# A change to a kernel

A Trainium2 kernel in raw Bass. Each change is traced through the code before it is run; then its result is given, and at the end why.

## The inputs

From the reference program:

~~~python
kernel_name = 'mk_hybrid_d1_jaxref_r8_0af0e0'
~~~

The reference program's inputs, by name, type and shape:

~~~text
L0_attn_a_x: float32 [2, 2048, 128]
L0_attn_a_w_a: float32 [128, 128]
L0_attn_a_w_x: float32 [128, 128]
L0_attn_a_w_out: float32 [128, 64]
L0_attn_a_mat_v_real: float32 [64, 64]
L0_attn_a_mat_v_imag: float32 [64, 64]
L0_attn_a_last_hidden_real: float32 [64]
L0_attn_a_last_hidden_imag: float32 [64]
L0_attn_b_W_qkv: float32 [384, 128]
L0_attn_b_W_out: float32 [128, 128]
L0_ffn_norm_weight: float32 [128]
L0_ffn_router_weight: float32 [16, 128]
L0_ffn_router_bias: float32 [16]
L0_ffn_fc1_weight: float32 [16, 512, 128]
L0_ffn_fc1_bias: float32 [16, 512]
L0_ffn_fc2_weight: float32 [16, 128, 512]
L0_ffn_fc2_bias: float32 [16, 128]
~~~

## The kernel

This version passes the check below. Parts that the changes do not touch are left out, as marked.

~~~python
from contextlib import ExitStack
import concourse.bass as bass
from concourse import mybir
F32 = mybir.dt.float32
BF16 = mybir.dt.bfloat16
F16 = mybir.dt.float16
I32 = mybir.dt.int32
U32 = mybir.dt.uint32
ALU = mybir.AluOpType
ACT = mybir.ActivationFunctionType
AX = mybir.AxisListType
P = 128
EPS = 1e-5
class Count:
    def __init__(self, engine, sem):
        self.engine, self.sem, self.n = engine, sem, 0
    def did(self, instruction):
        instruction.then_inc(self.sem, 1)
        self.n += 1
    def settle(self):
        self.engine.wait_ge(self.sem, self.n)
    def step(self, instruction):
        self.did(instruction)
        self.settle()
def build(nc, x, wa, wx, wo, vr, vi, vrT, viT, h0r, h0i, wqkvT, woutT, nw, rwT, rb, f1T, f1b, f2T, f2b, out):
    NB, LT, D = x.shape
    INNER = vr.shape[0]
    NTOK = NB * LT
    NT = NTOK // P
    TPG = 4
    NG = NT // TPG
    GW = TPG * P
    NK = LT // GW
    LEVELS = LT.bit_length() - 1
    NE = rwT.shape[1]
    NF = f1T.shape[2]
    FT = NF // P
    CAP = NTOK // NE
    TW = D + NE
    NCH = P // NE
    FIRST = 4
    tab = [nc.dram_tensor(f"tab{f}", [NTOK, TW], F32).ap() for f in range(2)]
    acc = [nc.dram_tensor(f"acc{i}", [NTOK, D], F32).ap() for i in range(2)]
    outf = out.rearrange("b t d -> (b t) d")
    cntd = [nc.dram_tensor(f"cntd{f}", [P, GW], F32).ap() for f in range(2)]
    with ExitStack() as ctx:
        def sb(name, shape, dt=F32):
            return ctx.enter_context(nc.sbuf_tensor(name, shape, dt))
        def sem(name):
            return ctx.enter_context(nc.semaphore(name))
        ps = ctx.enter_context(nc.psum_tensor("ps", [P, 8, GW], F32))
        xs = sb("xs", [P, NT, D])
# ... lines 53 to 55 left out
        ident = sb("ident", [P, P])
        ones = sb("ones", [P, P])
        bst = sb("bst", [P, NT, 6])
# ... lines 59 to 62 left out
        VV = sb("VV", [INNER, 4, INNER])
        RT = sb("RT", [P, P])
        Rm = sb("Rm", [P, P])
        XX = sb("XX", [P, 2, P])
        Zm = sb("Zm", [P, P])
        BD = sb("BD", [P, 3, P])
# ... lines 69 to 71 left out
        def carve(n):
            off[0] += n
            return arena[:, off[0] - n:off[0]]
        av = carve(2 * LT).rearrange("p (c t) -> p c t", c=2)
        lev = carve(2 * LT).rearrange("p (c t) -> p c t", c=2)
        SS = carve(2 * LT).rearrange("p (c t) -> p c t", c=2)
        cI = SS[:, 0, 0:10 * P].rearrange("p (i d) -> p i d", i=10)
        XN = [[lev[:, 0, 1024:1536], lev[:, 0, 0:512], SS[:, 0, 1280:1792], SS[:, 1, 768:1280]],
              [lev[:, 1, 1024:1536], lev[:, 1, 0:512], SS[:, 1, 256:768], SS[:, 1, 1280:1792]]]
        XN = [[tiles.rearrange("p (t d) -> p t d", d=D) for tiles in row] for row in XN]
        PX = SS[:, 1, 0:2 * P].rearrange("p (i d) -> p i d", i=2)
        XC = carve(2 * (LT + 1)).rearrange("p (c t) -> p c t", c=2)
# ... lines 84 to 88 left out
        xrows = xs[:, :, :].rearrange("p (b j) d -> p b j d", b=NB)
        MB = tbf[:, 3600:3600 + 3 * 2 * D].rearrange("p (i b d) -> p i b d", i=3, b=NB)
# ... lines 91 to 102 left out
        same = sb("same", [P, P], F16)
        before = sb("before", [P, P], F16)
# ... lines 105 to 118 left out
        L = carve(GW)
# ... lines 120 to 131 left out
        RX = 8
        AHEAD = (RX - 1, RX - 2)
        XE = carve(RX * 2 * TW).rearrange("p (r h w) -> p r h w", r=RX, h=2)
# ... lines 135 to 142 left out
        HD = 8
        NH = D // HD
# ... lines 145 to 148 left out
        HW = GW // 2
# ... lines 150 to 152 left out
        VR = carve(HD * GW).rearrange("p (i t) -> p i t", i=HD)
# ... lines 154 to 160 left out
        RS = tbf[:, HD * GW:(HD + 1) * GW]
        QS = tbf[:, 0:HD * GW].rearrange("p (i t) -> p i t", i=HD)
        wb_in = sem("wb_in")
        ND = 7
        NORMED = (0, NG, NG + ND, 2 * NG + ND)
# ... lines 166 to 173 left out
        BY_POOL = (2, 4, 6, 7)
        def even_slot(i):
            return 2 + BY_POOL.index(i) if i in BY_POOL else sum(j not in BY_POOL for j in range(i)) % 2
        kn = ps[:, 3, :]
        def sums_of(r):
            return slice(HW * r + 1, HW * r + HW + 1)
        def last_of(r):
            return slice(HW * r + HW, HW * r + HW + 1)
        def sums_for(j, r):
            a = ring[:, j, HW * r:HW * r + HW + 1]
            return bass.AP(a.tensor, a.offset, [list(a.ap[0]), [1, HW], [1, 2]])
        def by_pairs(v):
            return v.rearrange("p (m t) -> p m t", t=2)
# ... lines 187 to 200 left out
        HALF_NG = NG // 2
# ... lines 202 to 207 left out
        NR = 32
        BITS = 10
        SPLIT = NR - 2
        DCOL = 5 * GW // 8
        NCOUNT = NR + 2
# ... lines 213 to 222 left out
        u_ready, u_used, s_ready = sem("u_ready"), sem("u_used"), sem("s_ready")
        lev_ready, raw_ready = sem("lev_ready"), sem("raw_ready")
        ao_ready, x1_ready = sem("ao_ready"), sem("x1_ready")
        PAIRS = (3.9,) * 8 + (3.4, 2.2)
        SLOPES = (3.9, 3.4, 2.2)
        N_PAIR, N_LAST = len(PAIRS), 2
        UNITS = [(i, part) for i in range(N_PAIR) for part in ("form", "square", "apply")]
        UNITS += [(i, part) for i in range(N_PAIR, N_PAIR + N_LAST) for part in ("form", "apply")]
        AT_ROOT, AT_FIRST, AT_STEP = 8, 12, 6
        BY_BLOCK = 2
        TOP = 6
        NTOP = LT >> TOP
        STRIDES = [1 << j for j in range(NTOP.bit_length() - 1)]
# ... lines 236 to 241 left out
        def level_done(lv):
            return (NK - 1) * BY_BLOCK + lv
        U_CHUNKS = [(0, GW // 2), (GW // 2, GW // 2)] + [(k * GW, GW) for k in range(1, NK)]
        block = ctx.enter_context(nc.Block())
        NSP = 3
        NACT = 3
        def store_gates(queue, f, q):
            queue.wait_ge(tab_ready, f + 1)
            queue.dma_start(tab[f][q * 1024:(q + 1) * 1024, D:TW].rearrange("(t p) w -> p t w", p=P), tb[:, 8 * q:8 * q + 8, D:TW]
                            ).then_inc(tab_stored, 16)
        def spread_counts(queue, f, c, done):
            queue.dma_start(csg[c * NE:(c + 1) * NE, :].rearrange("q (e t) -> q e t", e=NE),
                            cntd[f][c * NE:(c + 1) * NE, :].rearrange("e (q t) -> q e t", q=NE)).then_inc(done, 16)
        def load_x(queue, g):
            b, k = divmod(g, NK)
            queue.dma_start(xs[:, g * TPG:(g + 1) * TPG, :],
                            x[b, k * GW:(k + 1) * GW, :].rearrange("(t p) d -> p t d", p=P)).then_inc(x_in[g], 16)
        @block.sync
        def _(sp):
# ... lines 261 to 266 left out
            for b in range(NB):
                sp.dma_start(XC[64 * b:64 * b + 64, 0, 0:1], h0r).then_inc(h0_in, 16)
                sp.dma_start(XC[64 * b:64 * b + 64, 1, 0:1], h0i).then_inc(h0_in, 16)
            for i in range(4):
                sp.dma_start(VV[:, i, :], vr if i < 2 else vi).then_inc(wo_in, 16)
            sp.wait_ge(consts, 2)
            for b in range(NB):
                sp.dma_start(MB[64 * b:64 * b + 64, 2, b, :], wo).then_inc(wo_in, 16)
            sp.dma_start(nwc[:, :], nw).then_inc(fb_in, 16)
            sp.dma_start(b1[:, :, :], f1b).then_inc(fb_in, 16)
# ... lines 277 to 290 left out
            def feed(f):
                sp.wait_ge(x1_ready if f == 0 else x3_ready, NG)
                sp.dma_start(b2[:, :, :], f2b.partition_broadcast(P)).then_inc(b2_in, 16)
                for g in range(NG):
                    sp.dma_start((outf if f else acc[0])[g * GW:(g + 1) * GW, :].rearrange("(t p) w -> p t w", p=P),
                                 xs[:, g * TPG:(g + 1) * TPG, :]).then_inc(base_in, 16)
                sp.wait_ge(normed, NORMED[1 + 2 * f] + ND)
                sp.wait_ge(normed_pool, (NG - ND) * (f + 1))
                for q in range(4):
                    sp.dma_start(tab[f][q * 1024:(q + 1) * 1024, 0:D].rearrange("(t p) w -> p t w", p=P), tb[:, 8 * q:8 * q + 8, 0:D]
                                 ).then_inc(tab_stored, 16)
                sp.wait_ge(cnt_ready, f + 1)
                sp.dma_start(cntd[f][:, :], cnt).then_inc(cnt_stored, 16)
                sp.wait_ge(cnt_stored, 16 * (f + 1))
                for c in range(NSP):
                    spread_counts(sp, f, c, seg_in)
                store_gates(sp, f, 0)
                store_gates(sp, f, 1)
                if f:
                    sp.wait_ge(base_in, 16 * NG * 2)
                    sp.wait_ge(out_scattered, 32 * NE)
                    return
                sp.wait_ge(scattered[0], 32 * NE // 2)
                for g in range(NG):
                    sp.dma_start(xs[:, g * TPG:(g + 1) * TPG, :], acc[0][g * GW:(g + 1) * GW, :].rearrange("(t p) w -> p t w", p=P)
                                 ).then_inc(acc_in[g], 16)
                sp.wait_ge(scattered[1], 32 * NE // 2)
                for g in range(NG):
                    sp.dma_start(acc1[:, g * TPG:(g + 1) * TPG, :], acc[1][g * GW:(g + 1) * GW, :].rearrange("(t p) w -> p t w", p=P)
                                 ).then_inc(acc_in[g], 16)
            feed(0)
            for n in range(NG):
                sp.wait_ge(v_kept, n + 1)
                for i in range(HD):
# ... lines 325 to 327 left out
                    rows = vT[e * NH:(e + 1) * NH, n % 2, :]
                    sp.dma_start(VR[:, i, :], rows.rearrange("h (a t) -> h a t", a=1).to_broadcast([NH, HD, GW])).then_inc(vr_in[i], 16)
            feed(1)
        @block.gpsimd
        def _(pool):
            G = Count(pool, gstep)
# ... lines 334 to 370 left out
            def level(even, odd, B, n):
                t1 = scratch[:, 0:2 * n].rearrange("p (c t) -> p c t", c=2)
                t2 = scratch[:, 2 * n:4 * n].rearrange("p (c t) -> p c t", c=2)
                G.did(pool.tensor_tensor(t1, odd[:, 0:1, :].to_broadcast([P, 2, n]), even, ALU.mult))
                G.step(pool.tensor_tensor(t2, odd[:, 1:2, :].to_broadcast([P, 2, n]), even, ALU.mult))
                G.did(pool.tensor_tensor(B[:, 0, :], t1[:, 0, :], t2[:, 1, :], ALU.subtract))
                pool.tensor_tensor(B[:, 1, :], t1[:, 1, :], t2[:, 0, :], ALU.add).then_inc(lev_ready, 1)
                G.settle()
            for k in range(NK):
# ... lines 380 to 383 left out
                A = av[:, :, k * GW:(k + 1) * GW]
                for i in range(BY_BLOCK):
                    n = GW >> (i + 1)
                    B = lev[:, :, lv_at[i + 1] + k * n:lv_at[i + 1] + (k + 1) * n]
                    level(A[:, :, 0::2], A[:, :, 1::2], B, n)
                    pool.wait_ge(lev_ready, k * BY_BLOCK + i + 1)
                    A = B
            for lv in range(BY_BLOCK + 1, TOP + 1):
                n = LT >> lv
                A = lev[:, :, lv_at[lv - 1]:lv_at[lv - 1] + 2 * n]
                level(A[:, :, 0::2], A[:, :, 1::2], lev[:, :, lv_at[lv]:lv_at[lv] + n], n)
                pool.wait_ge(lev_ready, level_done(lv))
            for j, d in enumerate(STRIDES[:-1]):
                A = over_top[j]
                level(A[:, :, d:NTOP - d], A[:, :, 2 * d:NTOP], over_top[j + 1][:, :, 2 * d:NTOP], NTOP - 2 * d)
                pool.wait_ge(lev_ready, level_done(TOP + j + 1))
            def feed(f):
                pool.wait_ge(zeroed, 16 * NG)
                pool.wait_ge(normed, NORMED[1 + 2 * f] + 1)
                pool.tensor_copy(ident16, ident[:, :]).then_inc(ident16_ready, 1)
                for g in range(ND, NG):
                    for j in range(g * TPG, (g + 1) * TPG):
# ... lines 406 to 425 left out
                def gather(s):
                    e, h = divmod(s, 2)
                    if s == 0:
                        pool.wait_ge(idx_ready, 2 * f + 1)
                    elif s == 2 * FIRST:
                        pool.wait_ge(idx_ready, 2 * f + 2)
                    if e >= RX and h == 0:
                        pool.wait_ge(y_ready, f * NE + e - RX + 1)
                    i = h * NE + e
                    pool.indirect_dma_start(out=XE[:, e % RX, h, :], out_offset=None, in_=tab[f],
                                            in_offset=bass.IndirectOffsetOnAxis(ap=idx[:, i:i + 1], axis=0)
                                            ).then_inc(xe_in[e % RX], 16)
# ... lines 438 to 465 left out
                if f:
                    return
                for g in range(1, NG, 2):
                    t = slice(g * TPG, (g + 1) * TPG)
                    pool.wait_ge(acc_in[g], 32)
                    pool.tensor_tensor(xs[:, t, :], xs[:, t, :], acc1[:, t, :], ALU.add).then_inc(x_ready_pool, 1)
            feed(0)
            for n in range(NG):
# ... lines 474 to 508 left out
        def _(act):
# ... lines 510 to 513 left out
            act.wait_ge(consts, 1)
            nc.scalar.activation(s_rt[:, 0:1], ident[:, 0:1], ACT.Sqrt)
            act.wait_ge(inv_in, 16 * 8)
            nc.scalar.activation(Zm[:, :], Rm[:, :], ACT.Square, accum_out=nrm[:, 0:1]).then_inc(nw_sq, 1)
            def root(run):
                act.wait_ge(vp_ready, run + 1)
                nc.scalar.activation(s_rt, s_vp, ACT.Sqrt).then_inc(root_ready, 1)
            def keep_xT(run, n, g):
                act.wait_ge(transposed, run * NG + n + 1)
                nc.scalar.activation(xT[:, g * GW:(g + 1) * GW], ps[:, 7, :], ACT.Copy).then_inc(xT_ready, 1)
# ... lines 524 to 544 left out
            def roots(k):
                act.wait_ge(mag_ready, k + 1)
                if k >= 1:
                    act.wait_ge(proj_used, k)
                nc.scalar.activation(rt2, mag, ACT.Sqrt).then_inc(rooted, 1)
            for b in range(NB):
                inverse(AT_FIRST - 1 + b)
                keep_xT(0, b, b * NK)
            for k in range(NK):
                at = AT_FIRST + AT_STEP * k
                if k >= 1:
                    roots(k - 1)
                for i, raw in enumerate((av[:, :, k * GW:(k + 1) * GW], XC[:, :, 1 + k * GW:1 + (k + 1) * GW])):
                    act.wait_ge(projected, 2 * k + i + 1)
                    nc.scalar.activation(raw, ps[:, 2 * i:2 * i + 2, :], ACT.Copy).then_inc(raw_ready, 1)
                    inverse(at + 2 * i + 1)
                    if k + 1 < NK:
                        keep_xT(0, 2 * (k + 1) + i, i * NK + k + 1)
                    act.wait_ge(raw_ready, 2 * k + i + 1)
                    last = nc.scalar.activation(sq[:, 2 * i:2 * i + 2, :], raw, ACT.Square)
                    if i == 1:
                        last.then_inc(squared, 1)
                    inverse(at + 2 * i + 2)
                inverse(at + 6)
            roots(NK - 1)
            inverse(len(UNITS))
            act.wait_ge(nw_newT, N_PAIR + N_LAST + 1)
            lo_, hi_ = slice(0, 64), slice(64, 128)
            for to, frm, scale in ((BD[lo_, 0, lo_], XX[lo_, 1, lo_], 1.0), (BD[hi_, 0, hi_], XX[hi_, 1, hi_], 1.0),
                                   (BD[lo_, 1, lo_], XX[lo_, 1, hi_], 1.0), (BD[hi_, 1, hi_], XX[hi_, 1, lo_], -1.0),
                                   (BD[lo_, 2, lo_], XX[lo_, 1, hi_], -1.0), (BD[hi_, 2, hi_], XX[hi_, 1, lo_], 1.0)):
                last = nc.scalar.activation(to, frm, ACT.Copy, scale=scale)
            last.then_inc(bd_ready, 1)
            act.wait_ge(mt_prod, 1)
            for b, r in enumerate((lo_, hi_)):
                nc.scalar.activation(MB[r, 0, b, :], ps[r, 7, 0:D], ACT.Copy)
                last = nc.scalar.activation(MB[r, 1, b, :], ps[r, 7, D:2 * D], ACT.Copy, scale=-1.0)
            last.then_inc(mt_ready, 1)
            for n in range(2 * NK):
                act.wait_ge(ao_ready, n + 1)
                nc.scalar.activation(xrows[:, :, 2 * n:2 * n + 2, :], ps[:, n, :].rearrange("p (t b d) -> p b t d", t=2, b=NB),
                                     ACT.Copy).then_inc(x1_ready, 1)
            def feed(f):
                run = 1 + 2 * f
                root(run)
                act.wait_ge(fb_in, 16 * (2 + NCH))
                for n in range(NG):
                    act.wait_ge(transposed, run * NG + n + 1)
                    nc.scalar.activation(xT[:, n * GW:(n + 1) * GW], ps[:, 6 + n % 2, :], ACT.Copy, scale=nwc[:, 0:1]
                                         ).then_inc(xT_ready, 1)
                act.wait_ge(exp_in, f + 1)
                nc.scalar.activation(exs, exs, ACT.Exp).then_inc(exped, 1)
                act.wait_ge(even_ready, f + 1)
                with act.Fori(0, SPLIT, BITS) as r:
                    for j in range(BITS):
                        act.wait_ge(cand_ready, r + (j + 1 + f * NR))
                        with nc.allow_low_precision(reason="sums of signs up to 256 are exact"):
                            nc.scalar.activation(eq[:, DCOL:GW], even[:, DCOL:GW], ACT.Sign, bias=tk[:, 0:1], scale=-1.0,
                                                 accum_out=sg[:, 0:1]).then_inc(signed, 1)
                if f == 0:
                    act.wait_ge(wb_in, 32)
                    act.wait_ge(consts, 4)
                    nc.scalar.activation(WV.rearrange("p (e h) -> p e h", e=HD), wqkv[:, 2, :].rearrange("p (h e) -> p e h", h=NH), ACT.Copy)
                    nc.scalar.activation(spread_heads.rearrange("p (e h) -> p e h", e=HD),
                                         sel[:, 0:1, 0:NH].to_broadcast([P, HD, NH]), ACT.Copy).then_inc(wv_ready, 1)
                act.wait_ge(cnt_stored, 16 * (f + 1))
                for c in range(NSP, NSP + NACT):
                    spread_counts(act, f, c, seg_in_act)
                store_gates(act, f, 2)
                store_gates(act, f, 3)
                act.wait_ge(seg_diff, f + 1)
                nc.scalar.activation(cd16.rearrange("p (e t) -> p e t", e=NE)[:, :, 0:31],
                                     ps[:, 3, :].rearrange("p (e t) -> p e t", e=NE)[:, :, 0:31], ACT.Copy).then_inc(cd_ready, 1)
                for e in range(NE):
                    n = f * NE + e
                    act.wait_ge(h_prod, n + 1)
                    if n >= 2:
                        act.wait_ge(y_prod, n - 1)
                    for t in range(FT):
                        last = nc.scalar.activation(hT[:, e % 2, t, :],
                                                    ps[:, 2 * (e % 2) + t // 2, (t % 2) * CAP:(t % 2 + 1) * CAP],
                                                    ACT.Gelu, bias=b1[:, e, t:t + 1])
                    last.then_inc(h_ready, 1)
            feed(0)
            root(2)
            def norm(n):
                if n >= 2:
                    act.wait_ge(transposed, 2 * NG + n - 1)
                for t in range(TPG):
                    j = n * TPG + t
                    last = nc.scalar.activation(stage[:, (n % 2) * TPG + t, :], xs[:, j, :], ACT.Identity,
                                                scale=s_r[:, j:j + 1], bias=s_d[:, j:j + 1])
                last.then_inc(normed, 1)
            act.wait_ge(shift_ready, 1)
            def exp_min(prod, bank, ex, ready, neg, exped, n):
                act.wait_ge(prod, n + 1)
                if n >= 1:
                    act.wait_ge(ready, n)
                nc.scalar.activation(ex, ps[:, bank, :], ACT.Relu, scale=-1.0).then_inc(neg, 1)
                act.wait_ge(neg, n + 1)
                nc.scalar.activation(ex, ex, ACT.Exp, scale=-1.0).then_inc(exped, 1)
            def spread(n):
                act.wait_ge(rden_ready, n + 1)
                if n >= 2:
                    act.wait_ge(rep_prod, n - 1)
                nc.scalar.activation(rd[:, n % 2, :, :, :],
                                     rden.rearrange("p (t a h) -> p t a h", t=TPG, a=1).to_broadcast([P, TPG, HD, NH]), ACT.Copy
                                     ).then_inc(rd_ready, 1)
            def keep_spread(n):
                act.wait_ge(rep_prod, n + 1)
                if n >= 1:
                    act.wait_ge(on_ready, n)
                nc.scalar.activation(RS, ps[:, 7, :], ACT.Copy).then_inc(rs_ready, 1)
            def keep_v(n):
                act.wait_ge(v_prod, n + 1)
                if n >= 2:
                    act.wait_ge(state_ready, (n - 1) * HD)
                    act.wait_ge(own_ready, n - 1)
                nc.scalar.activation(vT[:, n % 2, :], ps[:, 2, :], ACT.Copy).then_inc(v_kept, 1)
            def keep_k_even(n):
                act.wait_ge(k_ready, n + 1)
                if n >= 2:
                    act.wait_ge(kv_even_ready, len(BY_POOL) * (n - 1))
                    act.wait_ge(z_ready, n - 1)
                nc.scalar.activation(k_even[:, n % 2, :], kn[:, 0::2], ACT.Copy).then_inc(k_even_ready, 1)
# ... lines 670 to 688 left out
        def _(pe):
            pe.wait_ge(consts, 1)
            def transposes(run, n, tiles):
                if run % 2 and n >= ND:
                    pe.wait_ge(normed_pool, (run // 2) * (NG - ND) + n - ND + 1)
                else:
                    pe.wait_ge(normed, NORMED[run] + n + 1)
                bank = 6 + n % 2 if run else 7
                if run * NG + n >= (2 if run else 1):
                    pe.wait_ge(xT_ready, run * NG + n - (1 if run else 0))
                for t in range(TPG):
                    last = nc.tensor.transpose(ps[:, bank, t * P:(t + 1) * P], tiles(t), ident[:, :])
                last.then_inc(transposed, 1)
            pe.wait_ge(nw_sq, 1)
# ... lines 703 to 705 left out
            def inverse(upto):
                while done[0] < min(upto, len(UNITS)):
# ... lines 708 to 710 left out
                    if part == "form":
                        nc.tensor.matmul(ps[:, 6, 0:P], ident[:, :], cI[:, c if pair else 9, :], start=True, stop=False)
                        pe.wait_ge(nw_new, i + 1)
                        nc.tensor.matmul(ps[:, 6, 0:P], RT[:, :], XX[:, 0, :], start=False, stop=True).then_inc(nw_Y, 1)
                    elif part == "square":
                        pe.wait_ge(nw_newT, i + 1)
                        nc.tensor.matmul(ps[:, 4, 0:P], ident[:, :], cI[:, 3 + c, :], start=True, stop=False, skip_group_check=True)
                        nc.tensor.matmul(ps[:, 4, P:2 * P], cI[:, 6 + c, :], XX[:, 1, :], start=False, stop=False,
                                         skip_group_check=True)
                        pe.wait_ge(nw_Z, i + 1)
                        nc.tensor.matmul(ps[:, 4, 0:P], Zm[:, :], Zm[:, :], start=False, stop=False, skip_group_check=True)
                        nc.tensor.matmul(ps[:, 4, P:2 * P], Zm[:, :], XX[:, 1, :], start=False, stop=True,
                                         skip_group_check=True).then_inc(nw_mid, 1)
                    else:
                        if pair:
# ... lines 726 to 733 left out
                    done[0] += 1
            for b in range(NB):
                inverse(AT_FIRST - 1 + b)
                transposes(0, b, lambda t: XN[b][0][:, t, :])
            pe.wait_ge(wab_in, 32)
            for k in range(NK):
                at = AT_FIRST + AT_STEP * k
                pe.wait_ge(xT_ready, 2 * k + 2)
                for i in range(2):
                    if k >= 1:
                        pe.wait_ge(raw_ready, 2 * (k - 1) + i + 1)
                    for q in (2 * i, 2 * i + 1):
                        for b in range(NB):
                            last = nc.tensor.matmul(ps[64 * b:64 * b + 64, q, :], waT[:, q, :],
                                                    xT[:, (b * NK + k) * GW:(b * NK + k + 1) * GW], start=True, stop=True)
                    last.then_inc(projected, 1)
                    inverse(at + 2 * i + 1)
                    if k + 1 < NK:
                        transposes(0, 2 * (k + 1) + i, lambda t: XN[i][k + 1][:, t, :])
                    inverse(at + 2 * i + 2)
                inverse(at + 6)
            pe.wait_ge(wo_in, 16 * (2 + 4))
            pe.wait_ge(xT_ready, NG)
            nc.tensor.matmul(ps[:, 7, 0:D], VV[:, 0:2, :].rearrange("p a b -> p (a b)"), MB[0:64, 2, 0, :], start=True, stop=True)
            nc.tensor.matmul(ps[:, 7, D:2 * D], VV[:, 2:4, :].rearrange("p a b -> p (a b)"), MB[0:64, 2, 0, :],
                             start=True, stop=True).then_inc(mt_prod, 1)
            inverse(len(UNITS))
            pe.wait_ge(bd_ready, 1)
            pe.wait_ge(h0_in, 16 * 4)
            for c, (t0, w) in enumerate(U_CHUNKS):
                bank = 4 + 2 * (c % 2)
                if c == 1:
                    pe.wait_ge(mt_ready, 1)
                if c >= 2:
                    pe.wait_ge(u_used, c - 1)
                pe.wait_ge(proj_used, (t0 + w - 1) // GW + 1)
                xr, xi = XC[:, 0, t0:t0 + w], XC[:, 1, t0:t0 + w]
                nc.tensor.matmul(ps[:, bank, 0:w], BD[:, 0, :], xr, start=True, stop=False)
                nc.tensor.matmul(ps[:, bank, 0:w], BD[:, 2, :], xi, start=False, stop=True)
                nc.tensor.matmul(ps[:, bank + 1, 0:w], BD[:, 1, :], xr, start=True, stop=False)
                nc.tensor.matmul(ps[:, bank + 1, 0:w], BD[:, 0, :], xi, start=False, stop=True).then_inc(u_ready, 1)
            pe.wait_ge(u_used, len(U_CHUNKS))
            pe.wait_ge(raw_ready, 2 * NK)
            def way_out(n, t, i, lhs):
                return nc.tensor.matmul(ps[:, n, t * 2 * D:(t + 1) * 2 * D], lhs, MB[:, i, :, :].rearrange("p b d -> p (b d)"),
                                        start=(i == 2 and t == 0), stop=(i == 1), skip_group_check=True)
            for n in range(2 * NK):
                for t in range(2):
                    at = (2 * n + t) * P + 1
                    way_out(n, t, 2, XC[:, 0, at:at + P])
                    nc.tensor.matmul(ps[:, n, t * 2 * D:(t + 1) * 2 * D], ident[:, :], xrows[:, :, 2 * n + t, :],
                                     start=False, stop=False, skip_group_check=True)
            for n in range(2 * NK):
                pe.wait_ge(s_ready, n // 2 + 1)
                for t in range(2):
                    at = (2 * n + t) * P
                    for i in range(2):
                        last = way_out(n, t, i, SS[:, i, at:at + P])
                last.then_inc(ao_ready, 1)
            def feed(f):
                run = 1 + 2 * f
                for n in range(NG):
                    transposes(run, n, lambda t: tb[:, n * TPG + t, 0:D])
                pe.wait_ge(router_in, 32)
                pe.wait_ge(xT_ready, run * NG + NG)
                for i in range(2):
                    for c in range(4):
                        g = 2 * c + i
                        last = nc.tensor.matmul(ps[32 * c:32 * c + 32, 0, :], rwp[:, i, :], xT[:, g * GW:(g + 1) * GW],
                                                start=(i == 0), stop=(i == 1), skip_group_check=True)
                last.then_inc(logit_prod, 1)
                pe.wait_ge(logit_ready, f + 1)
                for q in range(TPG):
                    last = nc.tensor.transpose(ps[:, 1, q * P:(q + 1) * P], L[:, q * P:(q + 1) * P], ident[:, :])
                last.then_inc(logit_T, 1)
                def total(k):
                    if k == 0:
                        pe.wait_ge(counted, f * NCOUNT + 1)
                    else:
                        pe.wait_ge(cand_ready, k + f * NR)
                    nc.tensor.matmul(ps[:, 2, 0:1], big[:, :], cf[:, 1:2], start=True, stop=False)
                    pe.wait_ge(counted, k + (f * NCOUNT + 1))
                    nc.tensor.matmul(ps[:, 2, 0:1], big[:, :], cf[:, 0:1], start=False, stop=True).then_inc(totalled, 1)
                def total_of_both(k):
                    pe.wait_ge(cand_ready, k + f * NR)
                    nc.tensor.matmul(ps[:, 2, 0:1], big[:, :], cf[:, 2:3], start=True, stop=False)
                    pe.wait_ge(counted, k + (f * NCOUNT + 1))
                    nc.tensor.matmul(ps[:, 2, 0:1], big[:, :], cf[:, 0:1], start=False, stop=False)
                    pe.wait_ge(signed, k + f * SPLIT)
                    nc.tensor.matmul(ps[:, 2, 0:1], half_less[:, :], sg[:, 0:1], start=False, stop=True).then_inc(totalled, 1)
# ... lines 824 to 853 left out
                def turn(e):
                    n = f * NE + e
                    pe.wait_ge(xe_in[e % RX], 32 * (f * NE // RX + e // RX + 1))
                    if n >= 2:
                        pe.wait_ge(xeT_ready, n - 1)
                    for h in range(2):
                        last = nc.tensor.transpose(ps[:, 4 + e % 2, h * P:(h + 1) * P],
                                                   XE[:, e % RX, h, 0:D], ident[:, :])
                    last.then_inc(xe_T, 1)
                turn(0)
# ... lines 864 to 888 left out
            def to_xT(m):
                pe.wait_ge(normed, NORMED[2] + m + 1)
                pe.wait_ge(x_ready, HALF_NG)
                pe.wait_ge(x_ready_pool, HALF_NG)
                if m >= 1:
                    pe.wait_ge(k_ready, m)
                for t in range(TPG):
                    last = nc.tensor.transpose(ps[:, 5, t * P:(t + 1) * P], stage[:, (m % 2) * TPG + t, :], ident[:, :])
                last.then_inc(transposed, 1)
            def project_q(m):
                pe.wait_ge(xT_ready, 2 * NG + m + 1)
                if m >= 1:
                    pe.wait_ge(q_ready, m)
                if m >= 2:
                    pe.wait_ge(rden_ready, m - 1)
                nc.tensor.matmul(ps[:, 6, :], wqkv[:, 0, :], xT[:, m * GW:(m + 1) * GW], start=True, stop=True).then_inc(q_prod, 1)
            def project_k(m):
                nc.tensor.matmul(ps[:, 5, :], wqkv[:, 1, :], xT[:, m * GW:(m + 1) * GW], start=True, stop=True).then_inc(k_prod, 1)
            def project_v(m):
                pe.wait_ge(xT_ready, 2 * NG + m + 1)
                if m == 0:
                    pe.wait_ge(wv_ready, 1)
                else:
                    pe.wait_ge(own_ready, m)
                nc.tensor.matmul(ps[:, 2, :], WV, xT[:, m * GW:(m + 1) * GW], start=True, stop=True).then_inc(v_prod, 1)
            def sum_own(n):
                pe.wait_ge(qk_ready, n + 1)
                pe.wait_ge(v_kept, n + 1)
                nc.tensor.matmul(ps[:, 2, 0:HW], spread_heads, qk[:, n % 2, :], start=True, stop=True).then_inc(own_sum, 1)
            def numerator_own(n):
                pe.wait_ge(own_ready, n + 1)
                nc.tensor.matmul(ps[:, 4, 0::2], ident[:, :], own[:, n % 2, :], start=False, stop=False, skip_group_check=True)
            def numerator(n, i):
                pe.wait_ge(qs_ready, n * HD + 4 * i + 4)
                if i == 0 and n >= 1:
                    pe.wait_ge(on_ready, n)
                for j in range(4):
                    last = nc.tensor.matmul(ps[32 * j:32 * j + 32, 4, :], sel[:, i, :], QS[:, 4 * i + j, :],
                                            start=(i == 0), stop=(i == 1), skip_group_check=True)
                last.then_inc(num_prod, 1)
            def denominator(n):
                pe.wait_ge(qz_ready, n + 1)
                if n + 1 < NG:
                    pe.wait_ge(q_ready, n + 2)
                for t in range(TPG):
                    last = nc.tensor.matmul(ps[:, 6, t * NH:(t + 1) * NH], Zc[:, n % 2, t * P:(t + 1) * P], sel[:, 0, 0:NH],
                                            start=True, stop=True)
                last.then_inc(den_prod, 1)
            def spread_reciprocals(n):
                pe.wait_ge(rd_ready, n + 1)
                if n >= 1:
                    pe.wait_ge(x3_ready, n)
                for t in range(TPG):
                    last = nc.tensor.matmul(ps[:, 7, t * P:(t + 1) * P], rd[:, n % 2, t, :, :].rearrange("p e h -> p (e h)"), ident[:, :], start=True, stop=True)
                last.then_inc(rep_prod, 1)
            def project_out(n):
                pe.wait_ge(on_ready, n + 1)
                for t in range(TPG):
                    last = nc.tensor.matmul(ps[:, 7, t * P:(t + 1) * P], On[:, n % 2, t * P:(t + 1) * P], wou[:, :],
                                            start=True, stop=True)
                last.then_inc(fin_prod, 1)
# ... lines 950 to 975 left out
        def _(dve):
            V = Count(dve, dstep)
            def tt(o, a, b, op):
                return nc.vector.tensor_tensor(o, a, b, op)
            def ts(o, a, s1, s2, op0, op1=None, **kw):
                if op1 is None:
                    return nc.vector.tensor_scalar(o, a, s1, s2, op0, **kw)
                return nc.vector.tensor_scalar(o, a, s1, s2, op0, op1, **kw)
            def stt(o, a, s, b, op0, op1, **kw):
                return nc.vector.scalar_tensor_tensor(o, a, s, b, op0, op1, **kw)
            def stats(g):
                for t in range(TPG):
                    V.did(nc.vector.bn_stats(bst[:, g * TPG + t, :], xs[:, g * TPG + t, :]))
            def scales(run, mul, eps):
                V.settle()
                V.did(tt(s_d, bst[:, :, 1], bst[:, :, 4], ALU.subtract))
                V.did(tt(s_w, bst[:, :, 2], bst[:, :, 5], ALU.add))
                V.step(tt(s_mean, bst[:, :, 1], bst[:, :, 4], ALU.add))
                V.did(nc.vector.tensor_scalar(s_mean, s_mean, 0.5, None, ALU.mult))
                V.step(tt(s_d, s_d, s_d, ALU.mult))
                V.step(nc.vector.scalar_tensor_tensor(s_w, s_d, P / 4.0, s_w, ALU.mult, ALU.add))
                nc.vector.tensor_scalar(s_vp, s_w, mul / P, eps, ALU.mult, ALU.add).then_inc(vp_ready, 1)
                dve.wait_ge(root_ready, run + 1)
                V.step(nc.vector.reciprocal(s_r, s_rt))
                V.step(tt(s_q, s_r, s_r, ALU.mult))
                V.step(tt(s_q, s_q, s_vp, ALU.mult))
                V.step(nc.vector.tensor_scalar(s_q, s_q, -0.5, 1.5, ALU.mult, ALU.add))
                V.step(tt(s_r, s_r, s_q, ALU.mult))
            def normalise(run, n, g, dst):
                for t in range(TPG):
                    j = g * TPG + t
                    last = nc.vector.tensor_scalar(dst(t), xs[:, j, :], s_mean[:, j:j + 1], s_r[:, j:j + 1],
                                                   ALU.subtract, ALU.mult)
                last.then_inc(normed, 1)
            dve.wait_ge(consts, 1)
            V.did(nc.vector.memset(BD[:, :, :], 0.0))
            for i, a in enumerate(SLOPES):
                for j, value in enumerate((2 / a, a - a * a / 4, a / 2)):
                    V.did(nc.vector.tensor_scalar(cI[:, 3 * j + i, :], ident[:, :], value, None, ALU.mult))
            V.did(nc.vector.tensor_scalar(cI[:, 9, :], ident[:, :], 2.0, None, ALU.mult))
            order = [b * NK + k for k in range(NK) for b in range(NB)]
            for g in order[:1]:
                dve.wait_ge(x_in[g], 16)
                stats(g)
            dve.wait_ge(inv_in, 16 * 8)
            dve.wait_ge(nw_sq, 1)
# ... lines 1022 to 1031 left out
            for g in order[1:]:
                dve.wait_ge(x_in[g], 16)
                stats(g)
            scales(0, 1.0, EPS)
            def norm_a(k):
                for b in range(NB):
                    normalise(0, 2 * k + b, b * NK + k, lambda t: XN[b][k][:, t, :])
            def coefficients(k):
# ... lines 1040 to 1048 left out
                X = XC[:, :, 1 + k * GW:1 + (k + 1) * GW]
                V.did(tt(X, X, rt2[:, 1:2, :].to_broadcast([P, 2, GW]), ALU.mult))
                V.step(tt(rec, rec, rt2[:, 0, :], ALU.mult))
                A = av[:, :, k * GW:(k + 1) * GW]
# ... lines 1053 to 1080 left out
            for c, (t0, w) in enumerate(U_CHUNKS):
                H = w // 2
                dve.wait_ge(u_ready, c + 1)
                dve.wait_ge(proj_used, (t0 + w - 1) // GW + 1)
                e, o = slice(t0, t0 + w, 2), slice(t0 + 1, t0 + w, 2)
                U = ps[:, 4 + 2 * (c % 2):6 + 2 * (c % 2), 0:w]
                times(av[:, 0:1, e], av[:, 1:2, e], H, U[:, :, 0::2], SS[:, :, e], False)
                v = mag[:, :, 0:H]
                tt(v, SS[:, :, e], U[:, :, 1::2], ALU.add).then_inc(u_used, 1)
                dve.wait_ge(u_used, c + 1)
                times(av[:, 0:1, o], av[:, 1:2, o], H, v, SS[:, :, o], False)
            for lv in range(1, TOP):
                s, n = 1 << lv, LT >> (lv + 1)
                dve.wait_ge(lev_ready, level_done(lv))
                A = lev[:, :, lv_at[lv]:lv_at[lv] + 2 * n]
                for c0 in range(0, n, GW):
                    w = min(GW, n - c0)
                    q = SS[:, :, s - 1 + c0 * 2 * s::2 * s][:, :, 0:w]
                    o = SS[:, :, 2 * s - 1 + c0 * 2 * s::2 * s][:, :, 0:w]
                    times(A[:, 0:1, 2 * c0 + 1::2][:, :, 0:w], A[:, 1:2, 2 * c0 + 1::2][:, :, 0:w], w, q, o, True)
            for j, d in enumerate(STRIDES):
                dve.wait_ge(lev_ready, level_done(TOP + j))
                w, s, A = NTOP - d, 1 << TOP, over_top[j]
                ends = SS[:, :, s - 1::s]
                times(A[:, 0:1, d:], A[:, 1:2, d:], w, ends[:, :, 0:w], ends[:, :, d:], True)
            for lv in range(TOP - 1, -1, -1):
                s, n = 1 << lv, (LT >> (lv + 1)) - 1
                A = lev[:, :, lv_at[lv]:lv_at[lv] + 2 * (n + 1)] if lv else av
                part = GW if lv else GW // 2
                for c0 in range(0, n, part):
                    w = min(part, n - c0)
                    q = SS[:, :, 2 * s - 1 + c0 * 2 * s::2 * s][:, :, 0:w]
                    o = SS[:, :, 3 * s - 1 + c0 * 2 * s::2 * s][:, :, 0:w]
                    times(A[:, 0:1, 2 * c0 + 2::2][:, :, 0:w], A[:, 1:2, 2 * c0 + 2::2][:, :, 0:w], w, q, o, True,
                          s_ready if lv == 0 else None, c0 // part + 1)
            for n in range(2 * NK):
                dve.wait_ge(x1_ready, n + 1)
                for j in (2 * n, 2 * n + 1, NT // 2 + 2 * n, NT // 2 + 2 * n + 1):
                    V.did(nc.vector.bn_stats(bst[:, j, :], xs[:, j, :]))
            def feed(f):
                run = 1 + 2 * f
                scales(run, 1.0 + EPS, EPS * EPS)
                dve.wait_ge(zeroed, 16 * NG)
                for g in range(ND):
                    normalise(run, g, g, lambda t: tb[:, g * TPG + t, 0:D])
                dve.wait_ge(logit_prod, f + 1)
                ts(L, ps[:, 0, :], rbc[:, 0:1], None, ALU.add).then_inc(logit_ready, 1)
                dve.wait_ge(logit_ready, f + 1)
                Lu, evenu = L.bitcast(U32), even.bitcast(U32)
                ts(evenu, Lu, 1, 1, ALU.logical_shift_right, ALU.logical_shift_left).then_inc(even_ready, 1)
                dve.wait_ge(logit_T, f + 1)
                lt = ps[:, 1, :].rearrange("p (t e) -> p t e", e=NE)
                ex = exs.rearrange("p (t e) -> p t e", e=NE)
                def over(v):
                    return v.rearrange("p (t e) -> p t e", e=1).to_broadcast([P, NT, NE])
                V.step(nc.vector.tensor_reduce(smx, lt, AX.X, ALU.max))
                tt(ex, lt, over(smx), ALU.subtract).then_inc(exp_in, 1)
                cand, neg, thr, lo, hi, hit, miss, pos = (tku[:, i:i + 1] for i in range(8))
                junk = gt
                base = f * NCOUNT
                ts(junk, L, 0.0, None, ALU.is_ge, ALU.add, accum_out=cf[:, 0:1]).then_inc(counted, 1)
                dve.wait_ge(totalled, base + 1)
                V.did(ts(pos, ps[:, 2, 0:1], 0.0, None, ALU.is_gt))
                V.step(ts(neg, ps[:, 2, 0:1], 0.0, None, ALU.is_lt))
                V.did(tt(pb[:, 0:SPLIT], bits[:, 0:SPLIT], pos.to_broadcast([P, SPLIT]), ALU.mult))
                V.did(tt(nb[:, 0:SPLIT], bits[:, 0:SPLIT], neg.to_broadcast([P, SPLIT]), ALU.mult))
# ... lines 1147 to 1151 left out
                def bit(r):
                    ts(junk[:, 0:DCOL], even[:, 0:DCOL], cand.bitcast(F32), None, ALU.is_gt, ALU.add, accum_out=cf[:, 0:1]
                       ).then_inc(counted, 1)
                    tt(hit, cand, pb[:, bass.ds(r, 1)], ALU.bitwise_xor).then_inc(both_ready, 1)
                    tt(miss, cand, nb[:, bass.ds(r, 1)], ALU.bitwise_xor).then_inc(both_ready, 1)
                    dve.wait_ge(both_ready, r * 2 + (f * 2 * SPLIT + 2))
                    dve.wait_ge(totalled, r + (base + 2))
                    ts(cand.bitcast(F32), ps[:, 2, 0:1], miss.bitcast(F32), hit.bitcast(F32), ALU.max, ALU.min).then_inc(cand_ready, 1)
                    dve.wait_ge(cand_ready, r + (f * NR + 2))
# ... lines 1161 to 1169 left out
                T = thr.bitcast(F32)
# ... lines 1171 to 1200 left out
                def onehots(e0, e1):
                    for e in range(e0, e1):
                        last = ts(G16[:, e, :], srow[:, :], csg[:, 32 * e + 31:32 * e + 32], None, ALU.is_lt)
                    return last
                def slots(part, bank, e0, e1):
                    ne = e1 - e0
# ... lines 1207 to 1226 left out
                def keep_xe(e):
                    n = f * NE + e
                    dve.wait_ge(xe_T, n + 1)
                    if n >= 2:
                        dve.wait_ge(h_prod, n - 1)
                    ts(xeT[:, e % 2, :], ps[:, 4 + e % 2, 0:CAP], nwc[:, 0:1], None, ALU.mult
                       ).then_inc(xeT_ready, 1)
                keep_xe(0)
                keep_xe(1)
                for e in range(NE):
# ... lines 1237 to 1240 left out
                    if n >= 2:
                        if f and e >= 2:
                            dve.wait_ge(out_scattered, 32 * (e - 1))
                        else:
# ... lines 1245 to 1251 left out
                if f:
                    return
                for g in range(NG):
                    t = slice(g * TPG, (g + 1) * TPG)
                    if g % 2:
                        dve.wait_ge(x_ready_pool, g // 2 + 1)
                    else:
                        dve.wait_ge(acc_in[g], 32)
                        tt(xs[:, t, :], xs[:, t, :], acc1[:, t, :], ALU.add).then_inc(x_ready, 1)
                        dve.wait_ge(x_ready, g // 2 + 1)
                    stats(g)
            feed(0)
            scales(2, 1.0, EPS)
# ... lines 1265 to 1268 left out
            def take_q(n):
                dve.wait_ge(q_exp, n + 1)
                if n >= 2:
                    dve.wait_ge(qs_ready, HD * (n - 1))
                stt(qn[:, n % 2, :], ps[:, 6, :], 0.0, exq, ALU.max, ALU.add).then_inc(q_ready, 1)
            def take_k(n):
                dve.wait_ge(k_exp, n + 1)
                if n >= 1:
                    dve.wait_ge(kv_ready, products(n * HD - 1))
                stt(kn, ps[:, 5, :], 0.0, exk, ALU.max, ALU.add).then_inc(k_ready, 1)
# ... lines 1279 to 1292 left out
            def times_k(u):
                n, i = divmod(u, HD)
                dve.wait_ge(vr_in[i], 16 * (n + 1))
                if u >= 2:
                    dve.wait_ge(state_ready, u - 1)
                if i not in BY_POOL:
                    tt(kv_even[:, even_slot(i), :], kn[:, 0::2], VR[:, i, 0::2], ALU.mult).then_inc(kv_ready, 1)
                tt(ps[:, 0, u % 2 * HW:(u % 2 + 1) * HW], kn[:, 1::2], VR[:, i, 1::2], ALU.mult).then_inc(kv_ready, 1)
            def products(u):
                n, i = divmod(u, HD)
                return n * (2 * HD - len(BY_POOL)) + sum(1 if j in BY_POOL else 2 for j in range(i + 1))
            def running_sum(u):
                n, i = divmod(u, HD)
                dve.wait_ge(kv_ready, products(u))
                if i in BY_POOL:
                    dve.wait_ge(kv_even_ready, n * len(BY_POOL) + BY_POOL.index(i) + 1)
                if n >= 1:
                    dve.wait_ge(qs_ready, u - HD + 1)
                if n % NK:
                    dve.wait_ge(state_ready, u - HD + 1)
                nc.vector.tensor_tensor_scan(ring[:, i, sums_of(n % 2)], kv_even[:, even_slot(i), :], ps[:, 0, u % 2 * HW:(u % 2 + 1) * HW],
                                             ring[:, i, last_of(1 - n % 2)] if n % NK else 0.0, ALU.add, ALU.add).then_inc(state_ready, 1)
            def times_v(n):
                dve.wait_ge(own_sum, n + 1)
                if n >= 2:
                    dve.wait_ge(num_prod, 2 * (n - 1))
                tt(own[:, n % 2, :], ps[:, 2, 0:HW], vT[:, n % 2, 0::2], ALU.mult).then_inc(own_ready, 1)
            def take_den(n):
                dve.wait_ge(den_prod, n + 1)
                if n >= 1:
                    dve.wait_ge(rd_ready, n)
                V.step(ts(rden, ps[:, 6, 0:TPG * NH], 1e-6 * HD ** 0.5, None, ALU.max))
                nc.vector.reciprocal(rden, rden).then_inc(rden_ready, 1)
            def divide(n):
                dve.wait_ge(num_prod, 2 * (n + 1))
                dve.wait_ge(rs_ready, n + 1)
                if n >= 2:
                    dve.wait_ge(fin_prod, n - 1)
                tt(On[:, n % 2, :], ps[:, 4, :], RS, ALU.mult).then_inc(on_ready, 1)
            def add_out(n):
                dve.wait_ge(fin_prod, n + 1)
                row = xs[:, n * TPG:(n + 1) * TPG, :].rearrange("p t d -> p (t d)")
                tt(row, row, ps[:, 7, :], ALU.add).then_inc(x3_ready, 1)
                dve.wait_ge(x3_ready, n + 1)
                stats(n)
# ... lines 1338 to 1364 left out
def kernel(**inputs):
# ... lines 1366 to 1370 left out
    E, F, _ = i["ffn_fc1_weight"].shape
# ... lines 1372 to 1390 left out
    args = {k: nc.dram_tensor(f"in_{k}", v.shape, mybir.dt.from_np(v.dtype), kind="ExternalInput").ap() for k, v in arrays.items()}
    args["out"] = nc.dram_tensor("out_0", arrays["x"].shape, F32, kind="ExternalOutput").ap()
# ... lines 1393 to 1396 left out
~~~

## The check

Each version is built for the chip and then run in the instruction-level simulator with its race detector on. The run must end, and the outputs must be finite and agree with the reference within bounds. A version can fail by a data race, a semaphore race, a deadlock, NaN or inf, wrong values, a read of memory that it has not written, or a refusal by the build. The simulator fills memory that was never written with NaN and refuses most reads of bytes that still belong to an earlier tile.

## Change 1, to the kernel above

~~~diff
--- before.py
+++ after.py
@@ -581,8 +581,10 @@
                 last = nc.scalar.activation(MB[r, 1, b, :], ps[r, 7, D:2 * D], ACT.Copy, scale=-1.0)
             last.then_inc(mt_ready, 1)
             for n in range(2 * NK):
-                act.wait_ge(ao_ready, n + 1)
-                nc.scalar.activation(xrows[:, :, 2 * n:2 * n + 2, :], ps[:, n, :].rearrange("p (t b d) -> p b t d", t=2, b=NB),
+                m, b = divmod(n, NB)
+                g = b * NK + m
+                act.wait_ge(ao_ready, m + 1)
+                nc.scalar.activation(xs[:, g * TPG:(g + 1) * TPG, :].rearrange("p t d -> p (t d)"), ps[:, n, :],
                                      ACT.Copy).then_inc(x1_ready, 1)
             def feed(f):
                 run = 1 + 2 * f
@@ -774,21 +776,26 @@
                 nc.tensor.matmul(ps[:, bank + 1, 0:w], BD[:, 0, :], xi, start=False, stop=True).then_inc(u_ready, 1)
             pe.wait_ge(u_used, len(U_CHUNKS))
             pe.wait_ge(raw_ready, 2 * NK)
-            def way_out(n, t, i, lhs):
-                return nc.tensor.matmul(ps[:, n, t * 2 * D:(t + 1) * 2 * D], lhs, MB[:, i, :, :].rearrange("p b d -> p (b d)"),
-                                        start=(i == 2 and t == 0), stop=(i == 1), skip_group_check=True)
-            for n in range(2 * NK):
-                for t in range(2):
-                    at = (2 * n + t) * P + 1
-                    way_out(n, t, 2, XC[:, 0, at:at + P])
-                    nc.tensor.matmul(ps[:, n, t * 2 * D:(t + 1) * 2 * D], ident[:, :], xrows[:, :, 2 * n + t, :],
+            def way_out(m, t, i, values):
+                for b in range(NB):
+                    rows = slice(64 * b, 64 * b + 64)
+                    last = nc.tensor.matmul(ps[:, 2 * m + b, t * D:(t + 1) * D], values[rows, :], MB[rows, i, b, :],
+                                            start=(i == 2 and t == 0), stop=(i == 1), skip_group_check=True)
+                return last
+            for m in range(NK):
+                for t in range(TPG):
+                    at = (TPG * m + t) * P + 1
+                    way_out(m, t, 2, XC[:, 0, at:at + P])
+                for b in range(NB):
+                    g = b * NK + m
+                    nc.tensor.matmul(ps[:, 2 * m + b, :], ident[:, :], xs[:, g * TPG:(g + 1) * TPG, :].rearrange("p t d -> p (t d)"),
                                      start=False, stop=False, skip_group_check=True)
-            for n in range(2 * NK):
-                pe.wait_ge(s_ready, n // 2 + 1)
-                for t in range(2):
-                    at = (2 * n + t) * P
+            for m in range(NK):
+                pe.wait_ge(s_ready, m + 1)
+                for t in range(TPG):
+                    at = (TPG * m + t) * P
                     for i in range(2):
-                        last = way_out(n, t, i, SS[:, i, at:at + P])
+                        last = way_out(m, t, i, SS[:, i, at:at + P])
                 last.then_inc(ao_ready, 1)
             def feed(f):
                 run = 1 + 2 * f
@@ -1115,8 +1122,7 @@
                           s_ready if lv == 0 else None, c0 // part + 1)
             for n in range(2 * NK):
                 dve.wait_ge(x1_ready, n + 1)
-                for j in (2 * n, 2 * n + 1, NT // 2 + 2 * n, NT // 2 + 2 * n + 1):
-                    V.did(nc.vector.bn_stats(bst[:, j, :], xs[:, j, :]))
+                stats(n % NB * NK + n // NB)
             def feed(f):
                 run = 1 + 2 * f
                 scales(run, 1.0 + EPS, EPS * EPS)
~~~

### Trace

1. Diff inventory, in order.
   - ACT hunk: `n` is split by `m, b = divmod(n, NB)`. The wait becomes `ao_ready` at `m + 1`. The copy goes from `ps[:, n, :]` to the four consecutive tiles of group `g = b * NK + m` in `xs`.
   - PE hunk, first part: `way_out(m, t, i, values)` issues two matmuls, one per 64-partition half, into banks `2 * m + b`, columns `t*D:(t+1)*D`. The first loop runs over `m`, with one 512-wide identity matmul of `xs` per bank.
   - PE hunk, second part: `s_ready` is waited at `m + 1`, and `ao_ready` is incremented once per `m`.
   - DVE hunk: four `bn_stats` calls become `stats(n % NB * NK + n // NB)`.

2. Sizes. The old code put `2 * 2 * D` columns in a bank of `GW = 512`, which gives D = 128. The 64-row halves and `xs` of `(b j)` use NB = 2. `TPG = 4`, and `store_gates` cuts four blocks of 1024 tokens, so NTOK = 4096, NT = 32, NG = 8, LT = 2048, NK = 4. Banks `2m + b` are 0..7 for m = 0..3, the same eight as before.

3. Does the block product stay the same? The old stationary operand was all 128 partitions and the moving one was `MB[:, i, :, :]`, both batches wide. The h0 DMAs show batch b in partitions `64 * b` to `64 * b + 64` of XC. MB's diagonal blocks are written by `MB[64 * b:64 * b + 64, 2, b, :]` (SP) and by `MB[r, 0, b, :]` and `MB[r, 1, b, :]` (ACT, r = lo_, hi_). The new operand `MB[rows, i, b, :]` reads exactly those blocks. The off-diagonal blocks are no longer read. Every byte has a writer: `wo_in` at `16 * (2 + 4)` covers i = 2, and `mt_ready` at c == 1 covers i = 0 and 1.

4. Operand legality. `values[rows, :]` is [64, 128], stationary, and `MB[rows, i, b, :]` is [64, 128], moving. Both start at partition 0 or both at 64. The output is 128 partitions by 128 fp32, inside a bank. The Trainium skill's TensorE page takes the row tile position from the operands' start partition, with 0/32/64/96 allowed, and the column from the output's start, here 0. The identity matmul has K = 128, N = 512 fp32 = 2048 bytes, exactly one bank. Its `xs` slice of four contiguous tiles flattens to one run. Legal.

5. Can the two row tiles meet in one bank? For m = 0 the order is b0→bank 0, b1→bank 1, repeated for t = 0..3. Partitions 0..63 always go to even banks and 64..127 to odd ones, in both loops. The identity matmuls use the whole array: bank 0, then bank 1. The PSUM page warns of different row tiles of one tiling mode in one bank at once. No bank ever receives both 64-row tiles, and the full-array matmul occupies the rows that either tile uses. Bank 7 was used earlier by the K = 64 VV products on partitions 0..63, but `mt_ready` and the later U chunks with `u_used` stand between. Closed by the bank index `2 * m + b`.

6. Accumulation bits. Bank 0 in the first loop gets t = 0 with `start=True`, which clears the whole bank's bits over all four quadrants and writes columns 0..127. Then t = 1, 2, 3 with start False find clear bits and overwrite columns 128..511. Is the identity add issued only after t = 3? Yes: its `for b` loop stands after the `t` loop, so every column has its bit set and `xs` is added. The second loop uses i = 0, 1, neither of which satisfies `i == 2`, so both add. Bank 1 is the same with b = 1, and m = 3 covers banks 6 and 7. Each column gets D-term, x, and two state terms, as before.

7. Positions. XC for m = 0, t = 0 starts at 1; for m = 2, t = 1, at 9*128 + 1 = 1153; for m = 3, t = 3, at 1921, ending at 2049 = LT + 1. SS ends at 2048. Column block t of bank `2m + b` is token tile 4m + t of batch b, and the identity term reads tile (b*4 + m)*4 + t of `xs`. With `xrows` holding b outermost, that is 16b + 4m + t, the same token. Agreement.

8. Is SS ready at `s_ready` m + 1? At level 0 the part is 256, `o` starts at 2 + 2*c0, so chunk 1 writes 2, 4, ..., 512. Odd entries came from earlier levels. m = 0 reads 0..511; chunk 2 reaches 1024 and m = 1 reads 512..1023; the last chunk has 255 entries, to 2046, and m = 3 reads up to 2047. The internals of `times` are left out, but the value passed, `c0 // part + 1`, matches. The old `n // 2 + 1` took the same four values.

9. Semaphore counts. `ao_ready` now rises to 4. ACT waits 1, 1, 2, 2, 3, 3, 4, 4, all met. Does the increment, which sits on the b = 1 matmul, also cover the bank of b = 0? `way_out` returns the b = 1, i = 1, t = 3 matmul, the last issued, and the TensorE page states that matmuls complete in program order, concurrent tiles included. So bank 2m is finished when ACT reads it. `x1_ready` still rises by one per n to 8, which meets SP's wait for `NG` and DVE's n + 1. Other waits on `ao_ready` in left-out lines cannot be checked.

10. Bank sharing while ACT drains. After `ao_ready` = 1, ACT reads banks 0 and 1 while PE writes banks 2 and 3. After 2, ACT reads banks 2 and 3 while PE goes to 4 and 5. No bank is revisited by the loop. Later `feed(0)` transposes into banks 6 and 7 wait on `normed`, whose increments come on DVE after its wait for all eight `x1_ready`. No conflict.

11. ACT writes `xs` while PE may still read it as the moving operand? All identity matmuls precede the first `ao_ready` increment in PE order, so every `xs` read is complete before n = 0 writes. n = 1 writes tiles 16..19, whose identity read was also in the first loop. The earlier normalisation reads on DVE precede the `s_ready` increments on that queue, and `norm_a`'s results were awaited by PE through `normed`.

12. PSUM before the first loop. Banks 4..7 are free by `u_used` at `len(U_CHUNKS)`, banks 0..3 by `raw_ready` at `2 * NK`. Both waits are kept unchanged ahead of the new loops.

13. DVE indices. n = 0 → g 0; n = 1 → 4; n = 2 → 1; n = 5 → 4 + 2 = 6; n = 7 → 7. ACT's g for n = 5: m = 2, b = 1, g = 6; for n = 7, g = 7. Equal, so each `stats` reads the four tiles just written. `stats` issues four counted `bn_stats`, the same count as the removed loop, and `scales` settles them.

14. Names. `m`, `b`, `g` in ACT and PE are loop locals. The printed later functions take m as a parameter or bind g themselves, and the lambdas on b were called at once. No stale binding is visible.

15. Forecast. No fault was found. The riskiest new access is the pair of 64-row tiles accumulating side by side. It is closed by `ps[:, 2 * m + b, ...]`, which keeps the tiles in separate banks, and by in-order matmul completion behind `last.then_inc(ao_ready, 1)`. The remaining doubt is a left-out user of `ao_ready`. The version should pass.

Verdict before the run: it passes the check (chance of passing: 88 in 100).

### Result

The version passed the check. It also gave the right result on a Trainium2 chip.

## Why change 1 passed

A near version failed with a data race:

~~~text
PsumBankConflict: PSUM bank conflict (core 0): PE WRITE(ps) and the earlier PE WRITE(ps) both use PSUM bank 0, partitions 0-31, and nothing orders them: the earlier instruction is PE instruction #176 and engine PE is only synchronized with PE instructions through #175. PSUM collision: two Tensor Engine matmuls from different row tiles (stationary operands at SBUF partitions 0 and 64, tiling mode 64x128) write the same PSUM bank quadrant (partitions 0-127 and 0-127) without ordering. The PE array runs different row tiles of one tiling mode concurrently; on trn2 this is NRT error 1004 (PSUM_COLLISION) at 4 or more fp32 columns per matmul and silently wrong sums at 1-2 columns.
[cut]
~~~

From that version to this one (the hunks that bear on the fault; 2 others are left out):

~~~diff
--- before.py
+++ after.py
@@ -775,22 +777,24 @@
             pe.wait_ge(u_used, len(U_CHUNKS))
             pe.wait_ge(raw_ready, 2 * NK)
-            def way_out(n, t, i, lhs):
+            def way_out(m, t, i, values):
                 for b in range(NB):
-                    rows, at = slice(64 * b, 64 * b + 64), (2 * t + b) * D
-                    last = nc.tensor.matmul(ps[:, n, at:at + D], lhs[rows, :], MB[rows, i, b, :],
-                                            start=(i == 2 and t == 0 and b == 0), stop=(i == 1), skip_group_check=True)
+                    rows = slice(64 * b, 64 * b + 64)
+                    last = nc.tensor.matmul(ps[:, 2 * m + b, t * D:(t + 1) * D], values[rows, :], MB[rows, i, b, :],
+                                            start=(i == 2 and t == 0), stop=(i == 1), skip_group_check=True)
                 return last
-            for n in range(2 * NK):
-                for t in range(2):
-                    at = (2 * n + t) * P + 1
-                    way_out(n, t, 2, XC[:, 0, at:at + P])
-                    nc.tensor.matmul(ps[:, n, t * 2 * D:(t + 1) * 2 * D], ident[:, :], xrows[:, :, 2 * n + t, :],
+            for m in range(NK):
+                for t in range(TPG):
+                    at = (TPG * m + t) * P + 1
+                    way_out(m, t, 2, XC[:, 0, at:at + P])
+                for b in range(NB):
+                    g = b * NK + m
+                    nc.tensor.matmul(ps[:, 2 * m + b, :], ident[:, :], xs[:, g * TPG:(g + 1) * TPG, :].rearrange("p t d -> p (t d)"),
                                      start=False, stop=False, skip_group_check=True)
-            for n in range(2 * NK):
-                pe.wait_ge(s_ready, n // 2 + 1)
-                for t in range(2):
-                    at = (2 * n + t) * P
+            for m in range(NK):
+                pe.wait_ge(s_ready, m + 1)
+                for t in range(TPG):
+                    at = (TPG * m + t) * P
                     for i in range(2):
-                        last = way_out(n, t, i, SS[:, i, at:at + P])
+                        last = way_out(m, t, i, SS[:, i, at:at + P])
                 last.then_inc(ao_ready, 1)
             def feed(f):
~~~

The change replaces one 128-row product per tile by two 64-row products, `values[rows, :]` with `rows = slice(64 * b, 64 * b + 64)`. The stationary operands then start at partitions 0 and 64, two different row tiles. The place to break is their PSUM bank. The rule is on the PSUM page and in the message: matmuls from different row tiles of one tiling mode must not write one bank quadrant unordered.

The output `ps[:, 2 * m + b, t * D:(t + 1) * D]` keeps it: b = 0 writes only even banks, b = 1 only odd ones. The full-array identity matmul, one per bank, uses both halves' rows.

The near version put both halves into `ps[:, n, at:at + D]` with `at = (2 * t + b) * D`: different columns, same bank. The message names exactly that: bank 0, stationary operands at partitions 0 and 64, mode 64x128, PE instruction #176 and a following PE write. Disjoint columns did not help, because a collision is per bank and quadrant.

The move to one bank per batch also makes `start=(i == 2 and t == 0)` once per bank, so the bits are cleared once and t = 1..3 overwrite clear columns. ACT and DVE follow with the same g: 0, 4, 1, 5, 2, 6, 3, 7. This version also gave the right result on a chip.

The trace in hindsight. Step 5 decided it: it asked whether two row tiles can meet in one bank and closed it with `2 * m + b`; the near version's message confirms that as the real risk. Step 6 closed the second risk, the single bit clear per bank.

Recounted: eight banks, `ao_ready` to 4, `x1_ready` to 8, XC ends at 2049, last level-0 chunk 255 entries to 2046, g = 6 for n = 5. 

Step 8 rested in part on the left-out `times`, and step 9 left open unseen waits on `ao_ready`; step 11 leaned on `norm_a`, whose calls are left out. The pass settles these for this version.

To carry over. When a matmul is split into products of one tiling mode whose stationary operands start at different partitions, check that each row tile accumulates in its own PSUM bank, or that their writes to one bank quadrant are ordered; separate columns of one bank do not keep them apart.
